# A change to a kernel

A Trainium2 kernel in raw Bass. Each change is traced through the code before it is run; then its result is given, and at the end why.

## The inputs

The reference program's inputs, by name, type and shape:

~~~text
x: float32 [128, 64, 256]
cond_2048: float32 [128, 512]
itok_S_0_1023: int32 [64]
mask_BxS_ik0: int32 [128, 64]
L0_cond_norm_scale: float32 [256]
L0_cond_norm_bias: float32 [256]
L0_cond_Wq: float32 [256, 256]
L0_cond_bq: float32 [256]
L0_cond_Wk: float32 [256, 256]
L0_cond_bk: float32 [256]
L0_cond_Wv: float32 [256, 256]
L0_cond_bv: float32 [256]
L0_cond_film_emb_W: float32 [512, 512]
L0_cond_film_emb_b: float32 [512]
L0_cond_film_norm_scale: float32 [256]
L0_cond_film_norm_bias: float32 [256]
L0_cond_film_out_W: float32 [256, 256]
L0_cond_film_out_b: float32 [256]
L1_cond_W_ada: float32 [512, 768]
L1_cond_b_ada: float32 [768]
L1_cond_gamma: float32 [256]
L1_cond_beta: float32 [256]
L1_cond_W_in: float32 [256, 1024]
L1_cond_conv_w: float32 [512, 1, 4]
L1_cond_conv_b: float32 [512]
L1_cond_W_xp: float32 [512, 96]
L1_cond_W_dt: float32 [64, 512]
L1_cond_b_dt: float32 [512]
L1_cond_A_log: float32 [512, 16]
L1_cond_D_param: float32 [512]
L1_cond_W_out: float32 [512, 256]
~~~

## The kernel

This version passes the check below. Parts that the changes do not touch are left out, as marked.

~~~python
from contextlib import ExitStack
import concourse.bass as bass
from concourse import mybir
ALU = mybir.AluOpType
ACT = mybir.ActivationFunctionType
AX = mybir.AxisListType
F32 = mybir.dt.float32
I32 = mybir.dt.int32
P = 128
BATCH, STEPS, D = 128, 64, 256
COND = 512
HEADS = 16
DH = D // HEADS
FB = D // P
TILES = BATCH * STEPS // P
SEQS = P // STEPS
DI, DS, DTR, TAPS = 512, 16, 64, 4
CB = DI // P
KC = COND // P
T = 4
CHUNKS = STEPS // T
TOK = T * P
ITEMS = DS * T
GROUP = 4
HALF = T // 2
BLOCK = GROUP * HALF
BLOCKS = ITEMS // BLOCK
HTOK = HALF * P
DECAY_BANKS = 4
ON_SCALAR = (1, 3, 5, 16, 26, 36, 45, 47, 49, 51, 53, 55, 57, 59, 61, 63)
RING = 8
LAG = 5
EPS = 1e-5
XRING = 10
AHEAD = 2
# ... lines 36 to 41 stand in the diff
    x_tok = x.rearrange("b t f -> (b t) f")
    mask_flat = mask.rearrange("b t -> (b t)")
    resid = nc.dram_tensor("resid", (BATCH * STEPS, D), F32, kind="Internal").ap()
    normed = nc.dram_tensor("normed", (BATCH * STEPS, D), F32, kind="Internal").ap()
    ssm_out = nc.dram_tensor("ssm_out", (BATCH, STEPS, D), F32, kind="Internal").ap()
    resid_seq = resid.rearrange("(b t) f -> b t f", t=STEPS)
    normed_seq = normed.rearrange("(b t) f -> b t f", t=STEPS)
    with ExitStack() as ctx:
        def sem(name):
            return ctx.enter_context(nc.semaphore(name))
        def sb(name, shape, stack=ctx, dt=F32):
            return stack.enter_context(nc.sbuf_tensor(name, shape, dt))
# ... lines 54 to 59 stand in the diff
        eye_sum = sb("eye_sum", [P, 2 * DS])
        w_out = sb("w_out", [P, CB, D])
        d_diag = sb("d_diag", [P, CB, P])
        decay_rate = sb("decay_rate", [P, CB, DS])
        taps = sb("taps", [P, CB, TAPS])
        col = sb("col", [P, 32])
        conv_bias, dt_bias, d_col = (col[:, 4 * i:4 * i + 4] for i in range(3))
        ns_col, nb_col, bk_col, fns_col, fnb_col = (col[:, 12 + 2 * i:14 + 2 * i] for i in range(5))
        fb_col = col[:, 22:26]
        mod_scale = sb("mod_scale", [P, D])
        mod_shift = sb("mod_shift", [P, D])
        mod_gate = sb("mod_gate", [P, D])
        attn_mem = ExitStack()
        xt = sb("xt", [P, XRING, D], attn_mem)
# ... lines 74 to 90 left out
        mask_i = sb("mask_i", [STEPS, P], attn_mem, I32)
        mask_f = sb("mask_f", [STEPS, P], attn_mem)
        keep = sb("keep", [P, TILES], attn_mem)
        order_i = sb("order_i", [1, STEPS], attn_mem, I32)
        order_f = sb("order_f", [1, 2, STEPS], attn_mem)
        mask_bc = sb("mask_bc", [P, MRING, P], attn_mem, I32)
# ... lines 97 to 108 left out
        kT = sb("kT", [P, 2, FB * SEQS, STEPS], attn_mem)
# ... lines 110 to 119 left out
        x1 = sb("x1", [P, 2, D], attn_mem)
        xh = sb("xh", [P, 2, D], attn_mem)
        attn_mem.close()
        ssm_mem = ExitStack()
        xg = sb("xg", [P, T, D], ssm_mem)
        hT = sb("hT", [P, FB, TOK], ssm_mem)
        raw = sb("raw", [P, CB, (TAPS - 1) * P + TOK], ssm_mem)
        tmp = sb("tmp", [P, CB, TOK], ssm_mem)
        dtrT = sb("dtrT", [P, TOK], ssm_mem)
        xs, dtT, dtx, zs = ([None, None] for _ in range(4))
        for par in range(2):
            xs[par] = sb(f"xs{par}", [P, CB, TOK], ssm_mem)
            dtT[par] = sb(f"dtT{par}", [P, CB, TOK], ssm_mem)
# ... lines 133 to 149 stand in the diff
        y_bank = bank[0:HALF]
        dec_bank = bank[2:2 + DECAY_BANKS]
        side_bank = bank[6:8]
        s_x = [sem(f"x_loaded{i}") for i in range(XRING)]
        s_mk = [sem(f"mask_row_loaded{i}") for i in range(MRING)]
        s_cols = sem("columns_loaded")
        s_attn_w = sem("attention_weights_loaded")
        s_cond = sem("conditioning_loaded")
        s_ssm_w = sem("mamba_weights_loaded")
        s_pool = sem("pool_constants")
        s_const = sem("constants_done")
        s_ve = sem("vector_setup")
        s_ae = sem("scalar_setup")
# ... lines 163 to 170 left out
        S = {n: sem(n) for n in names}
# ... lines 172 to 174 left out
        def apart(eng):
            eng.sem_inc(s_apart, 1)
        def later(eng, s, tile, need=1):
            eng.wait_ge(s, tile + need)
        def reuse(eng, s, tile, slots):
            if tile >= slots:
                eng.wait_ge(s, tile + (1 - slots))
        def attention_iterations(eng, iteration):
# ... lines 183 to 193 left out
        s_xs, s_zs = sem("xs_ready"), sem("zs_ready")
        s_softexp, s_dt = sem("softplus_steps"), sem("dt_ready")
        s_dtxT = sem("dt_times_x")
        s_decay = sem("decay_ready")
        s_turned = sem("decay_turned")
        s_kept = sem("state_decayed")
        s_state = sem("state_updated")
        s_scaled_p = sem("state_scaled_gpsimd")
        s_scaled_a = sem("state_scaled_scalar")
        s_summed = sem("scaled_state_summed")
        s_skip = sem("skip_term_added")
        s_gated = sem("y_gated")
        s_yo = sem("y_rows_ready")
# ... lines 207 to 214 stand in the diff
        s_log0 = sem("first_softplus_logs")
        s_carry0 = sem("first_conv_carry_vector")
        s_tap_v = sem("second_chunk_taps_added_vector")
        s_out = sem("out_stored")
        B1, B2, B3 = ITEMS, 2 * ITEMS, 3 * ITEMS
        def at(start, *slots):
            return tuple(start + s for s in slots)
        SLOTS = {"dtr": at(B1, 13, 14), "out1": at(B3, 9, 10, 11), "dt0": at(B1, 18), "z0": at(B1, 16, 17),
                 "bcT": at(B1, 20, 21), "dt1": at(B1, 23), "bc": at(B1, 24, 25), "z1": at(B1, 28, 29),
                 "dt2": at(B1, 27), "z2": at(B1, 32, 33), "dt3": at(B1, 31), "z3": at(B1, 35, 36),
                 "h0": at(0, 38), "h1": at(0, 39), "u0": at(0, 43, 44), "u1": at(0, 46, 48), "u2": at(0, 50, 52),
                 "u3": at(0, 54, 55), "out0": at(B2, 60, 61, 63),
                 "x0": at(B1, 57), "x1": at(B1, 59), "x2": at(B2, 2), "x3": at(B2, 5)}
# ... lines 228 to 230 left out
        MOVE_AFTER = {"dtr": 2, "bcT": 2}
        X_COPY = tuple(SLOTS[f"x{t}"][0] + 1 for t in range(T))
        MODULATE, CARRY, LN = at(0, 14, 18), B1 + 9, B1 + 36
        SOFTPLUS = at(B1, *range(39, 39 + 2 * CB))
        ROWS = {"out1": B3 + 12, "out0": B3 + 0}
        BODIES = range(CHUNKS + 1)
        FIRST = [(0, "h0"), (0, "h1"), (0, "u0"), (0, "u1"), (0, "u2"), (0, "u3"), (1, "h0"), (1, "h1"), (1, "u0"),
                 (1, "u1"), (0, "z0"), (0, "z1"), (0, "dtr"), (0, "dt0"), (0, "dt1"), (1, "u2"), (0, "dt2"), (0, "bcT"),
                 (0, "dt3"), (1, "u3"), (0, "bc"), (0, "z2"), (0, "z3"), (0, "x0"), (0, "x1")]
        FIRST_SIDES = [(k, job) for k, job in FIRST if job[0] != "z"]
        BY_VECTOR = [(k, job) for k, job in FIRST if (k, job) in ((1, "u2"), (1, "u3")) or job[0] == "z"]
        def chunk_at(c, i, position):
            k = c + 2 - position // ITEMS
            return k if position % ITEMS == i and 0 <= k < CHUNKS else None
        SEQUENCE = {(job, k): n for n, (k, job) in enumerate(FIRST_SIDES)}
        COMPLETED = {(job, k): n for n, (k, job) in enumerate(FIRST)}
        for c in BODIES:
            for i in range(ITEMS):
                for job in SLOTS:
                    first, last = chunk_at(c, i, SLOTS[job][0]), chunk_at(c, i, SLOTS[job][-1])
                    if first is not None:
                        SEQUENCE[job, first] = len(SEQUENCE)
# ... lines 253 to 256 left out
        def side_of(k, job):
            if job[0] == "z" and k == 0:
                return dec_bank[int(job[1])]
            return side_bank[side_turn(k, job)[0]]
        def filled(eng, k, job):
            eng.wait_ge(s_side_filled, COMPLETED[job, k] + 1)
        def moved(eng, k, job):
            b, turn = side_turn(k, job)
            eng.wait_ge(s_side_moved[b], turn + 1)
        def side_free(eng, k, job):
            b, turn = side_turn(k, job)
            if turn > 0:
                eng.wait_ge(s_side_moved[b], turn)
        def reached(eng, s, value):
            if value > 0:
                eng.wait_ge(s, value)
# ... lines 273 to 279 left out
        def taps_of(k):
            return POOL_TAPS if k != 1 else [(m, j) for m, j in POOL_TAPS if m >= HALF]
        def taps_to(k):
            return sum(len(taps_of(p)) for p in range(k))
        def taps_added(eng, k):
            eng.wait_ge(s_tapadd, taps_to(k + 1))
            if k == 1:
                eng.wait_ge(s_tap_v, HALF * (TAPS - 1))
        def softplus_steps(k):
            return k * (CB + 1) - (k > 0)
        def scanned(c):
            return 0 <= c < CHUNKS
        def item_of(i):
            block, k = i // BLOCK, i % BLOCK
            return block % (DS // GROUP) * GROUP + k % GROUP, block // (DS // GROUP) * HALF + k // GROUP
        def index_of(n, t):
# ... lines 296 to 318 stand in the diff
                eng.wait_ge(s_xh_out[q], 16 * TILES // 2 + 16)
        def mamba_sync(sp):
            attention_over(sp)
            sp.wait_ge(s_step, 5)
            def gather(c):
                for t in range(T):
                    row = sp.value_load(order[0:1, bass.ds(c * T + t, 1)], min_val=0, max_val=STEPS - 1)
                    sp.dma_start(gathered(c)[:, t:t + 1, :], normed_seq[:, bass.ds(row, 1), :]).then_inc(s_xg1 if c == 1 else s_xg, 16)
            gather(0)
            gather(1)
# ... lines 329 to 365 stand in the diff
        def mamba_gpsimd(gp):
# ... lines 367 to 372 stand in the diff
                    gp.tensor_tensor(gathered(c), gathered(c), mod_scale[:, None, :].to_broadcast([P, T, D]),
                                     ALU.mult).then_inc(s_modulated, 1)
                else:
                    gp.wait_ge(s_modulated, modulations(c) + 1)
                    gp.tensor_tensor(gathered(c), gathered(c), mod_shift[:, None, :].to_broadcast([P, T, D]),
                                     ALU.add).then_inc(s_modulated, 1)
            def scale_state(c, i):
                dst, h, cn = scaling(gp, c, i)
                apart(gp)
                gp.tensor_scalar(dst, h, cn, 1.0, ALU.mult, ALU.mult).then_inc(s_scaled_p, 1)
            def add_tap(k, which, step):
                m, j = POOL_TAPS[which]
                if (m, j) not in taps_of(k):
# ... lines 386 to 388 left out
                if step == 0:
                    if j == 0:
                        gp.wait_ge(s_tap0, k * CB + m + 1)
                    reached(gp, s_tapadd, done)
                    apart(gp)
                    gp.tensor_scalar(tap[:, :], raw[:, m, j * P:j * P + TOK], taps[:, m, j:j + 1], 1.0,
                                     ALU.mult, ALU.mult).then_inc(s_tapmul, 1)
                else:
                    gp.wait_ge(s_tapmul, done + 1 - len(POOL_TAPS))
                    gp.tensor_tensor(x, x, tap[:, :], ALU.add).then_inc(s_tapadd, 1)
            def softplus_times_x(k, m, step):
                v = dtT[k % 2][:, m, :]
                if step == 0:
                    gp.wait_ge(s_softexp, softplus_steps(k + 1))
                    gp.tensor_tensor(v, v, tmp[:, m, :], ALU.add).then_inc(s_dt, 1)
                else:
                    gp.wait_ge(s_dt, k * CB + m + 1)
                    gp.tensor_tensor(tmp[:, m, :], v, xs[k % 2][:, m, :], ALU.mult).then_inc(s_dtxT, 1)
            def carry(k):
                taps_added(gp, k)
                apart(gp)
# ... lines 410 to 417 stand in the diff
                        add_tap(k, step // 2, step % 2)
                k = chunk_at(c, i, CARRY)
                if k is not None:
                    carry(k)
                for step, position in enumerate(MODULATE):
                    k = chunk_at(c, i, position)
                    if k is not None:
                        modulate(k, step)
                for step, position in enumerate(SOFTPLUS):
                    k = chunk_at(c, i, position)
                    if k is not None:
                        softplus_times_x(k, step // 2, step % 2)
            gp.wait_ge(s_modulated, modulations(1))
            for step in range(2):
                modulate(1, step)
            for which, (m, j) in enumerate(POOL_TAPS):
                if m == HALF:
                    for step in range(2):
                        add_tap(1, which, step)
            for c in BODIES:
                for i in range(ITEMS):
                    slot(c, i)
        def mamba_tensor(pe):
# ... lines 441 to 443 left out
            def turn_decay(c, i):
                n, t = item_of(i)
                pe.wait_ge(s_decay, (c * BLOCKS + i // BLOCK) * GROUP * CB + n % GROUP * CB + CB)
                reached(pe, s_state, c * ITEMS + i + 1 - DECAY_BANKS)
                if c == 0 and i < DECAY_BANKS:
                    pe.wait_ge(s_z0, i + 1)
                for m in range(CB):
                    mm = pe.transpose(dec_bank[i % DECAY_BANKS][:, m * P:(m + 1) * P],
                                      decay[:, i // BLOCK % 2, n % GROUP, m, t % HALF * P:(t % HALF + 1) * P],
                                      ident[:, :])
                mm.then_inc(s_turned, 1)
            def sum_state(c, i):
                n, t = item_of(i)
                scaled_item(pe, c, i)
                for m in range(CB):
                    mm = pe.matmul(y_bank[t % HALF][:, m * P:(m + 1) * P], scaled[:, i % RING, m * P:(m + 1) * P],
# ... lines 460 to 462 left out
            def skip_term(c, t):
                if t == 0:
                    pe.wait_ge(s_xs, c + 1)
                reached(pe, s_gated, c * T + t - HALF + 1)
                for m in range(CB):
                    mm = pe.matmul(y_bank[t % HALF][:, m * P:(m + 1) * P], d_diag[:, m, :],
# ... lines 469 to 471 left out
            def fill(k, job, piece):
                pieces = len(SLOTS[job])
                side = side_of(k, job)
# ... lines 475 to 478 left out
                if kind == "out":
                    if piece == 0:
                        pe.wait_ge(s_gated, k * T + 2 * b + 2)
# ... lines 482 to 486 left out
                elif kind == "z":
                    mm = pe.matmul(side[:, :], w_in[:, piece, DI + b * P:DI + (b + 1) * P], hidden(k)[:, piece, :],
                                   start=(piece == 0), stop=(piece == FB - 1))
                elif kind == "h":
                    pe.wait_ge(s_modulated, FB + b + 1 if k == 0 else modulations(k + 1))
                    for t in range(T):
                        mm = pe.transpose(side[:, t * P:(t + 1) * P], gathered(k)[:, t, b * P:(b + 1) * P], ident[:, :])
                elif kind == "u":
                    if piece == 0:
                        moved(pe, k, "h1")
                    mm = pe.matmul(side[:, :], w_in[:, piece, b * P:(b + 1) * P], hidden(k)[:, piece, :],
# ... lines 498 to 504 left out
                elif kind == "bcT":
# ... lines 506 to 508 left out
                elif kind == "bc":
                    if piece == 0:
                        moved(pe, k, "bcT")
                    for t in (2 * piece, 2 * piece + 1):
                        mm = pe.matmul(side[:, t * 2 * DS:(t + 1) * 2 * DS], bcT[:, t * P:(t + 1) * P], eye_sum[:, :],
# ... lines 514 to 523 left out
            SKIPS = [index_of(0, t) + LAG - 1 for t in range(T)]
            def slot(c, i):
                if i + 2 < ITEMS:
                    if scanned(c):
                        turn_decay(c, i + 2)
                elif scanned(c + 1):
                    turn_decay(c + 1, i + 2 - ITEMS)
                if scanned(c) and i in SKIPS:
# ... lines 532 to 537 left out
                if i >= LAG and scanned(c):
                    sum_state(c, i - LAG)
                if i < LAG and scanned(c - 1):
                    sum_state(c - 1, i - LAG + ITEMS)
# ... lines 542 to 546 left out
            for c in BODIES:
                for i in range(ITEMS):
                    slot(c, i)
        def mamba_scalar(act):
            attention_over(act)
            act.wait_ge(s_ssm_w, 16 * 7)
            def make_decay(c, block, e):
                half, n, m = block // (DS // GROUP), block % (DS // GROUP) * GROUP + e // CB, e % CB
                reached(act, s_turned, c * ITEMS + (block - 2) * BLOCK + GROUP + e // CB + 1)
# ... lines 556 to 559 left out
            def move(k, job):
                filled(act, k, job)
                side = side_of(k, job)
                kind, b = (job[:-1], int(job[-1])) if job[-1].isdigit() else (job, 0)
                if kind == "z":
                    ins = act.activation(zs[k % 2][:, b, :], side[:, :], ACT.Copy)
                elif kind == "h":
                    ins = act.activation(hidden(k)[:, b, :], side[:, :], ACT.Copy)
                elif kind == "u":
# ... lines 569 to 572 left out
                    ins = act.activation(raw[:, b, (TAPS - 1) * P:], side[:, :], ACT.Copy)
                elif kind == "dtr":
                    ins = act.activation(dtrT[:, :], side[:, :], ACT.Copy)
                elif kind == "bcT":
                    ins = act.activation(bcT[:, :], side[:, :], ACT.Copy)
                elif kind == "bc":
                    ins = act.activation(bc[:, k % 2, :, :].rearrange("p a b -> p (a b)"),
                                         side[:, 0:T * 2 * DS], ACT.Copy)
                elif kind == "dt":
                    if b == 0:
                        reached(act, s_decay, (k - 1) * BLOCKS * GROUP * CB)
                    act.activation(dtT[k % 2][:, b, :], side[:, :], ACT.Relu, bias=dt_bias[:, b:b + 1])
                    ins = act.activation(tmp[:, b, :], side[:, :], ACT.Abs, bias=dt_bias[:, b:b + 1])
                ins.then_inc(s_side_moved[side_turn(k, job)[0]], 1)
                if kind == "u":
                    moved(act, k, job)
                    if b == 0:
                        reached(act, s_skip, (k - 1) * T)
# ... lines 591 to 604 left out
                if k == 0:
                    act.wait_ge(s_z0, CB)
                else:
                    for b in range(CB):
                        moved(act, k, f"z{b}")
                z = zs[k % 2][:, :, :].rearrange("p a b -> p (a b)")
                act.activation(z, z, ACT.Silu).then_inc(s_zs, 1)
            def softplus_log(k):
                act.wait_ge(s_softexp, softplus_steps(k) + CB)
                act.activation(flat, flat, ACT.Ln, bias=1.0).then_inc(s_softexp, 1)
            def slot(c, i):
                for e in (2 * (i % BLOCK), 2 * (i % BLOCK) + 1):
                    if i // BLOCK + 1 < BLOCKS:
                        if scanned(c):
# ... lines 619 to 627 stand in the diff
                    if k is not None and job[:3] != "out" and job[0] != "x":
                        move(k, job)
                for start, silu in ((SILU, silu_x), (SILU + B1, silu_z)):
                    k = chunk_at(c, i, start)
                    if k is not None:
                        silu(k)
                k = chunk_at(c, i, LN)
                if k is not None:
                    softplus_log(k)
            for k, job in FIRST:
                if job == "dtr":
                    silu_x(k)
                    act.activation(decay_rate[:, :, :], decay_rate[:, :, :], ACT.Exp).then_inc(s_prep_a, 1)
                    act.wait_ge(s_prep_a, 1)
# ... lines 642 to 650 left out
            for c in BODIES:
                for i in range(ITEMS):
                    slot(c, i)
            final_rows(act, 1)
        def mamba_vector(ve):
            attention_over(ve)
            def keep_state(c, i):
                n, t = item_of(i)
                h = state[:, n, :] if t % HALF == 0 else fresh[:, n % GROUP, :]
                ve.wait_ge(s_turned, c * ITEMS + i + 1)
                reached(ve, s_state, c * ITEMS + i + 1 - GROUP)
                ve.tensor_tensor(dec_bank[i % DECAY_BANKS][:, :], dec_bank[i % DECAY_BANKS][:, :], h, ALU.mult)\
                    .then_inc(s_kept, 1)
            def feed_state(c, i):
                n, t = item_of(i)
                if n == 0:
                    moved(ve, c, f"x{t}")
                ve.wait_ge(s_kept, c * ITEMS + i + 1)
                scaled_item(ve, c, i - (BLOCK if t % HALF == 0 else ITEMS // 2))
                ve.scalar_tensor_tensor(state_of(n, t), dtx[c % 2][:, t, :], bc[:, c % 2, t, n:n + 1],
                                        dec_bank[i % DECAY_BANKS][:, :], ALU.mult, ALU.add).then_inc(s_state, 1)
            def gate(c, t):
                if t == 0:
                    ve.wait_ge(s_zs, c + 1)
                ve.wait_ge(s_summed, c * ITEMS + index_of(DS - 1, t) + 1)
                z = zs[c % 2][:, :, t * P:(t + 1) * P]
                ve.tensor_tensor(z, y_bank[t % HALF][:, :].rearrange("p (a b) -> p a b", b=P), z, ALU.mult)\
                    .then_inc(s_gated, 1)
# ... lines 679 to 686 stand in the diff
                ve.sem_inc(s_yo, 1)
            def copy_x(k, t):
                filled(ve, k, f"x{t}")
                ve.tensor_copy(dtx[k % 2][:, t, :], side_of(k, f"x{t}")[:, :])\
                    .then_inc(s_side_moved[side_turn(k, f"x{t}")[0]], 1)
            def two_slots(c, i):
                if scanned(c):
                    keep_state(c, i)
                    keep_state(c, i + 1)
                for t in range(T):
                    if scanned(c - 1) and t >= HALF and i == index_of(0, t) + 2 - ITEMS // 2:
                        gate(c - 1, t)
                    if scanned(c) and t < HALF and i == index_of(0, t) + 2 + ITEMS // 2:
                        gate(c, t)
                if scanned(c):
# ... lines 702 to 705 left out
                for s in (i, i + 1):
                    for t in range(T):
# ... lines 708 to 714 left out
            def first_modulation():
                blocks = [xg[:, :, b * P:(b + 1) * P] for b in range(FB)]
                ve.wait_ge(s_xg, 16 * T)
                for b, g in enumerate(blocks):
                    ve.tensor_tensor(g, g, mod_scale[:, None, b * P:(b + 1) * P].to_broadcast([P, T, P]), ALU.mult)\
                        .then_inc(s_modulated, 1)
                for b, g in enumerate(blocks):
                    ve.wait_ge(s_modulated, b + 1)
                    ve.tensor_tensor(g, g, mod_shift[:, None, b * P:(b + 1) * P].to_broadcast([P, T, P]), ALU.add)\
                        .then_inc(s_modulated, 1)
            def first_taps(k, m, s_added):
                x = xs[k][:, m, :]
                ve.wait_ge(s_tap0, k * CB + m + 1)
                for j in range(TAPS - 1):
                    done = m * (TAPS - 1) + j
                    reached(ve, s_added, done)
                    ve.scalar_tensor_tensor(x, raw[:, m, j * P:j * P + TOK], taps[:, m, j:j + 1], x, ALU.mult, ALU.add)\
                        .then_inc(s_added, 1)
            def first_carry(m):
                ve.wait_ge(s_tapadd, (m + 1) * (TAPS - 1))
                ve.tensor_copy(raw[:, m, 0:(TAPS - 1) * P], raw[:, m, TOK:TOK + (TAPS - 1) * P]).then_inc(s_carry0, 1)
            def first_move(k, job):
                b, side = int(job[1]), side_of(k, job)
                filled(ve, k, job)
                if job[0] == "z":
                    ve.tensor_copy(zs[k][:, b, :], side[:, :]).then_inc(s_z0, 1)
                else:
# ... lines 742 to 745 left out
                    ve.tensor_scalar(xs[k][:, b, :], raw[:, b, (TAPS - 1) * P:], taps[:, b, TAPS - 1:TAPS],
                                     conv_bias[:, b:b + 1], ALU.mult, ALU.add).then_inc(s_tap0, 1)
            def first_softplus():
                for m in range(CB):
                    v = dtT[0][:, m, :]
                    ve.wait_ge(s_log0, m + 1)
                    ve.tensor_tensor(v, v, tmp[:, m, :], ALU.add).then_inc(s_dt, 1)
# ... lines 753 to 756 left out
            for m in range(CB):
                first_taps(0, m, s_tapadd)
                if m < HALF:
                    first_carry(m)
            for m in range(HALF, CB):
                first_carry(m)
            for m in range(HALF):
                first_taps(1, m, s_tap_v)
            for k, job in BY_VECTOR:
                if job == "z2":
                    first_softplus()
                first_move(k, job)
            copy_x(0, 0)
            ve.wait_ge(s_zeroed, 1)
# ... lines 771 to 782 stand in the diff
                for dst, src in ((ns_col, norm_scale), (nb_col, norm_bias), (bk_col, bk),
                                 (fns_col, film_norm_scale), (fnb_col, film_norm_bias), (fb_col, film_b),
                                 (conv_bias, conv_b), (dt_bias, b_dt), (d_col, D_param)):
                    sp.dma_start(dst, src.rearrange("(c p) -> p c", p=P)).then_inc(s_cols, 16)
            sp.dma_start(cond_s[:, :], cond).then_inc(s_cond, 16)
            sp.dma_start(film_w[:, :, :], film_W.rearrange("(c p) n -> p c n", p=P)).then_inc(s_cond, 16)
            sp.dma_start(ada_w[:, :, :], W_ada.rearrange("(c p) n -> p c n", p=P)).then_inc(s_cond, 16)
            sp.dma_start(b_mod[:, :], b_ada.rearrange("(a n) -> a n", a=1)).then_inc(s_cond, 16)
            sp.dma_start(gamma_bc[:, :], gamma.rearrange("(a n) -> a n", a=1).to_broadcast([P, D])).then_inc(s_cond, 16)
            sp.dma_start(beta_bc[:, :], beta.rearrange("(a n) -> a n", a=1).to_broadcast([P, D])).then_inc(s_cond, 16)
            sp.dma_start(mask_i[:, :], mask_flat.rearrange("(k p) -> k p", p=P)).then_inc(s_cond, 16)
            sp.dma_start(order_i[:, :], itok.rearrange("(a n) -> a n", a=1)).then_inc(s_cond, 16)
            for dst, src in ((w_qv[:, :, 0:D], Wq), (w_qv[:, :, D:2 * D], Wv), (w_k[:, :, :], Wk),
# ... lines 796 to 799 left out
            def load(k):
                reuse(sp, S["x1_ready"], k, XRING)
                apart(sp)
                sp.dma_start(xt[:, k % XRING, :], x_tok[k * P:(k + 1) * P, :]).then_inc(s_x[k % XRING], 16)
                reuse(sp, S["mneg_ready"], k, MRING)
                apart(sp)
# ... lines 806 to 808 left out
            def iteration(j, stages):
# ... lines 810 to 812 left out
                if 7 in stages:
                    k = j - 7
                    later(sp, S["xh_ready"], k)
                    apart(sp)
                    sp.dma_start(normed[k * P:(k + 1) * P, :], xh[:, k % 2, :]).then_inc(s_xh_out[k % 2], 16)
                if 6 in stages:
                    k = j - 6
                    later(sp, S["x1_ready"], k)
                    apart(sp)
                    sp.dma_start(resid[k * P:(k + 1) * P, :], x1[:, k % 2, :]).then_inc(s_x1_out[k % 2], 16)
                if j == 3:
                    for dst, src in ((w_in[:, :, :], W_in), (w_xp[:, :, :], W_xp), (w_out[:, :, :], W_out)):
# ... lines 825 to 832 left out
        def _(gp):
# ... lines 834 to 850 left out
            def iteration(j, stages):
                done = [n for n, stage in enumerate((1, 5, 7)) if stage in stages]
                if done:
                    p, n = (j - 1) % 2, slice(done[0], done[-1] + 1)
                    for norm in done:
                        later(gp, S[("x_meanvar", "y_meanvar", "x1_meanvar")[norm]], j - (1, 5, 7)[norm])
                    apart(gp)
                    gp.tensor_scalar(rstd[:, n, p, 1:2], mv[:, n, p, 1:2], EPS, None, ALU.add).then_inc(S["var_plus"], 1)
# ... lines 859 to 863 left out
                if 3 in stages:
# ... lines 865 to 867 left out
                    gp.tensor_tensor(kk, kk, krec[:, :, None].to_broadcast([P, FB * SEQS, STEPS]), ALU.mult)\
                        .then_inc(S["k_normed"], 1)
                if 5 in stages:
                    k = j - 5
                    reuse(gp, S["ynT_ready"], k, 1)
                    apart(gp)
                    normalise(yn[:, :], yt[:, :], 1, k % 2, "y_norm")
                if 7 in stages:
                    k = j - 7
                    gp.wait_ge(s_xh_out[k % 2], 16 * (k // 2) + 16)
                    apart(gp)
                    normalise(xh[:, k % 2, :], x1[:, k % 2, :], 2, k % 2, "xh_ready")
                if 0 in stages:
                    gp.wait_ge(s_mk[j % MRING], 16 * (j // MRING) + 16)
                    reuse(gp, S["k_biased"], j, MRING)
                    apart(gp)
                    gp.tensor_scalar(mneg[:, j % MRING, :], mask_bc[:, j % MRING, :], 1.0, -1e30,
                                     ALU.is_equal, ALU.mult).then_inc(S["mneg_ready"], 1)
                if 2 in stages:
# ... lines 887 to 889 left out
                    gp.tensor_tensor(x, x, b_fo[:, :], ALU.add).then_inc(S["x_biased"], 1)
# ... lines 891 to 893 left out
        def _(pe):
# ... lines 895 to 900 left out
            pe.transpose(bank[1][:, 0:TILES], mask_f[:, :], ident[0:STEPS, 0:STEPS]).then_inc(s_pe, 1)
# ... lines 902 to 915 left out
            def heads_product(k, q):
                rows = slice(q * STEPS, (q + 1) * STEPS)
# ... lines 918 to 921 left out
            def iteration(j, stages):
# ... lines 923 to 954 left out
                if 4 in stages:
# ... lines 956 to 958 left out
                    for i in range(4):
                        q, h = i // FB, i % FB
                        mm = pe.matmul(b_y[q * STEPS:(q + 1) * STEPS, h * P:(h + 1) * P],
                                       kq[:, k % 2, D + h * P + q * STEPS:D + h * P + (q + 1) * STEPS],
# ... lines 963 to 994 left out
        def _(act):
# ... lines 996 to 999 left out
            def iteration(j, stages):
                if 1 in stages:
# ... lines 1002 to 1004 left out
                    for c in range(FB):
                        ins = act.activation(xnT[:, k % 2, c, :], b_xT[:, c * P:(c + 1) * P], ACT.Identity,
                                             scale=ns_col[:, c:c + 1], bias=nb_col[:, c:c + 1])
                    ins.then_inc(S["xnT_ready"], 1)
# ... lines 1009 to 1026 left out
                if 5 in stages:
# ... lines 1028 to 1030 left out
                    for c in range(FB):
                        for q in range(SEQS):
                            a, b = c * P + q * STEPS, k * SEQS + q
                            ins = act.activation(fu[:, a:a + STEPS], b_ynT[:, a:a + STEPS], ACT.Identity,
                                                 scale=film_s[:, c, b:b + 1], bias=film_t[:, c, b:b + 1])
                    ins.then_inc(S["film_in"], 1)
# ... lines 1037 to 1042 left out
        def _(ve):
            for q in range(2):
                for stored in (s_x1_out[q], s_xh_out[q], s_y_out[q]):
                    ve.sem_inc(stored, 16)
            ve.wait_ge(s_ae, 1)
            ve.scalar_tensor_tensor(cond_t[:, :], cond_t[:, :], 1.0, cond_s[:, :], ALU.add, ALU.mult)\
                .then_inc(s_step, 1)
            ve.wait_ge(s_step, 1)
            ve.tensor_scalar(cond_s[:, :], cond_t[:, :], 0.5, None, ALU.mult).then_inc(s_ve, 1)
            ve.tensor_scalar(mask_f[:, :], mask_i[:, :], 1.0, None, ALU.not_equal).then_inc(s_ve, 1)
            ve.tensor_copy(order_f[:, 0, :], order_i[:, :]).then_inc(s_step, 1)
            ve.wait_ge(s_step, 2)
            ve.tensor_scalar(order_f[:, 1, :], order_f[:, 0, :], 0.0, float(STEPS), ALU.is_lt, ALU.mult)\
                .then_inc(s_step, 1)
            ve.wait_ge(s_step, 3)
            ve.tensor_tensor(order_f[:, 0, :], order_f[:, 0, :], order_f[:, 1, :], ALU.add).then_inc(s_step, 1)
# ... lines 1059 to 1064 stand in the diff
            ve.wait_ge(s_cols, 16 * 9)
            for m in range(CB):
                ve.tensor_scalar(d_diag[:, m, :], ident[:, :], d_col[:, m:m + 1], 1.0, ALU.mult, ALU.mult)\
                    .then_inc(s_prep, 1)
            ve.tensor_reduce(eye_sum[:, :], ident[:, :].rearrange("p (g e) -> p e g", e=2 * DS), AX.X, ALU.add)\
                .then_inc(s_prep, 1)
            ve.wait_ge(s_pe, 3)
            for c in range(FB):
                ve.tensor_scalar(film_s[:, c, :], bank[2][:, c * P:(c + 1) * P], fb_col[:, c:c + 1], 1.0,
                                 ALU.add, ALU.add).then_inc(s_step, 1)
                ve.tensor_scalar(film_t[:, c, :], bank[2][:, (2 + c) * P:(3 + c) * P], fb_col[:, 2 + c:3 + c], None,
                                 ALU.add).then_inc(s_step, 1)
            ve.wait_ge(s_step, 10)
            for c in range(FB):
                ve.scalar_tensor_tensor(film_t[:, c, :], film_s[:, c, :], fnb_col[:, c:c + 1], film_t[:, c, :],
                                        ALU.mult, ALU.add).then_inc(s_step, 1)
# ... lines 1081 to 1085 left out
            ve.scalar_tensor_tensor(mod_scale[:, :], bank[3][:, D:2 * D], 1.0, gamma_bc[:, :], ALU.add, ALU.mult)\
                .then_inc(s_step, 1)
            ve.scalar_tensor_tensor(mod_shift[:, :], bank[3][:, D:2 * D], 1.0, beta_bc[:, :], ALU.add, ALU.mult)\
# ... lines 1089 to 1091 left out
            ve.tensor_tensor(mod_shift[:, :], bank[3][:, 0:D], mod_shift[:, :], ALU.add).then_inc(s_step, 1)
# ... lines 1093 to 1099 left out
            def row_meanvar(norm, k, stats_done, used, meanvar_done):
                later(ve, S[stats_done], k)
                reuse(ve, S[used], k, 2)
                apart(ve)
# ... lines 1104 to 1106 left out
            def iteration(j, stages):
# ... lines 1108 to 1110 left out
                if 3 in stages:
                    later(ve, S["q_exp"], k3)
                    reuse(ve, S["q_rec"], k3, 1)
                    ve.tensor_reduce(qsum[:, :], by_head(qe[:, k3 % 2, :]), AX.X, ALU.add).then_inc(S["q_sum"], 1)
                    later(ve, S["k_exp"], k3)
                    reuse(ve, S["k_rec"], k3, 1)
                    ve.tensor_reduce(ksum[:, :], kT[:, k3 % 2, :, :], AX.X, ALU.add).then_inc(S["k_sum"], 1)
# ... lines 1118 to 1122 left out
                if 2 in stages:
# ... lines 1124 to 1126 left out
                    for c in range(FB):
                        ins = ve.scalar_tensor_tensor(kk[:, c * SEQS:(c + 1) * SEQS, :].rearrange("p a b -> p (a b)"),
                                                      b_kT[:, c * P:(c + 1) * P], bk_col[:, c:c + 1],
                                                      mneg[:, k2 % MRING, :], ALU.add, ALU.add)
                    ins.then_inc(S["k_biased"], 1)
# ... lines 1132 to 1134 left out
                if 1 in stages:
# ... lines 1136 to 1138 left out
                    apart(ve)
# ... lines 1140 to 1152 left out
                if 6 in stages:
                    later(ve, S["film_tanh"], k6)
                    reuse(ve, S["proj_ready"], k6, 1)
                    ve.scalar_tensor_tensor(fs[:, :, :].rearrange("p a b -> p (a b)"), fth[:, :], 1.0, fu[:, :],
                                            ALU.add, ALU.mult).then_inc(S["film_act"], 1)
                if 2 in stages:
                    later(ve, S["qv_ready"], k2)
                    reuse(ve, S["v_ready"], k2, 1)
                    ve.tensor_tensor(qv[:, :], b_qvp[:, :], b_qv[:, :], ALU.add).then_inc(S["qv_biased"], 1)
                if 2 in stages:
                    later(ve, S["k_max"], k2)
                    ve.tensor_tensor(kk, kk, kmax[:, :, None].to_broadcast([P, FB * SEQS, STEPS]), ALU.subtract)\
# ... lines 1165 to 1177 left out
                if 6 in stages:
                    later(ve, S["proj_ready"], k6)
                    ve.wait_ge(s_x1_out[k6 % 2], 16 * (k6 // 2) + 16)
                    reuse(ve, S["xh_ready"], k6, 2)
                    later(ve, S["x_biased"], k6)
                    ve.tensor_tensor(x1[:, k6 % 2, :], b_fo_ps[:, 0:D], xt[:, k6 % XRING, :], ALU.add)\
                        .then_inc(S["x1_ready"], 1)
                if 4 in stages:
                    later(ve, S["y_scaled"], k4)
                    row_stats(yt[:, :], 1, k4, "y_stats", "y_meanvar")
                if 6 in stages:
                    later(ve, S["x1_ready"], k6)
                    row_stats(x1[:, k6 % 2, :], 2, k6, "x1_stats", "x1_meanvar")
                if 4 in stages:
                    row_meanvar(1, k4, "y_stats", "y_norm", "y_meanvar")
# ... lines 1193 to 1198 stand in the diff
        'L0_cond_film_emb_W', 'L0_cond_film_emb_b', 'L0_cond_film_norm_scale', 'L0_cond_film_norm_bias',
        'L0_cond_film_out_W', 'L0_cond_film_out_b', 'L1_cond_W_ada', 'L1_cond_b_ada', 'L1_cond_gamma',
        'L1_cond_beta', 'L1_cond_W_in', 'L1_cond_conv_w', 'L1_cond_conv_b', 'L1_cond_W_xp', 'L1_cond_W_dt',
        'L1_cond_b_dt', 'L1_cond_A_log', 'L1_cond_D_param', 'L1_cond_W_out']
_OUTS = [((BATCH, STEPS, D), 'float32')]
def kernel(**inputs):
    import numpy as _np
    import concourse.bacc as _bacc
    from concourse import mybir as _mybir
    from concourse.bass_utils import run_bass_kernel_spmd as _run
    nc = _bacc.Bacc("TRN2", target_bir_lowering=False, num_devices=1, dynamic_dma_scratch_size=8192)
    arrays, args = {}, []
    for name in _INS:
# ... lines 1212 to 1219 left out
    got = tuple(r.results[0][f"out_{i}_dram"] for i in range(len(_OUTS)))
    return got[0]
~~~

## The check

Each version is built for the chip and then run in the instruction-level simulator with its race detector on. The run must end, and the outputs must be finite and agree with the reference within bounds. A version can fail by a data race, a semaphore race, a deadlock, NaN or inf, wrong values, a read of memory that it has not written, or a refusal by the build. The simulator fills memory that was never written with NaN and refuses most reads of bytes that still belong to an earlier tile.

## Change 1, to the kernel above

~~~diff
--- before.py
+++ after.py
@@ -36,6 +36,10 @@
 MRING = 4
 STAGES = 8
 FIN = 8
+LATE = 3 * HALF
+STAGE = 2
+STAGES_IN = STEPS // STAGE
+ON_SCALAR_LAST = tuple(sorted(ON_SCALAR + (12, 20, 24, 28, 30, 32, 38, 40, 44)))
 def build(nc, x, cond, itok, mask, norm_scale, norm_bias, Wq, bq, Wk, bk, Wv, bv,
           film_W, film_b, film_norm_scale, film_norm_bias, film_out_W, film_out_b,
           W_ada, b_ada, gamma, beta, W_in, conv_w, conv_b, W_xp, W_dt, b_dt, A_log, D_param, W_out, out):
@@ -54,6 +58,7 @@
         ident = sb("ident", [P, P])
         ones_row = sb("ones_row", [1, P])
         order = sb("order", [1, STEPS], dt=I32)
+        late_order = sb("late_order", [1, STEPS], dt=I32)
         w_in = sb("w_in", [P, FB, 2 * DI])
         w_xp = sb("w_xp", [P, CB, DTR + 2 * DS])
         w_dt = sb("w_dt", [P, DI])
@@ -133,17 +138,16 @@
             dtx[par] = sb(f"dtx{par}", [P, T, DI], ssm_mem)
             zs[par] = sb(f"zs{par}", [P, CB, TOK], ssm_mem)
         bc = sb("bc", [P, 2, T, 2 * DS], ssm_mem)
-        tap = sb("tap", [P, TOK], ssm_mem)
-        bcT = sb("bcT", [P, TOK], ssm_mem)
+        tap_bcT = sb("tap_bcT", [P, 2, TOK], ssm_mem)
+        tap, bcT = tap_bcT[:, 0, :], tap_bcT[:, 1, :]
         decay = sb("decay", [P, 2, GROUP, CB, HTOK], ssm_mem)
         scaled = sb("scaled", [P, RING, DI], ssm_mem)
         state = sb("state", [P, DS, DI], ssm_mem)
         fresh = sb("fresh", [P, GROUP, DI], ssm_mem)
-        yo = sb("yo", [P, 2, 2, D], ssm_mem)
+        yo = sb("yo", [P, T, D], ssm_mem)
         ssm_mem.close()
         end_mem = ExitStack()
         fin_r = sb("fin_r", [P, STEPS, D], end_mem)
-        fin_y = sb("fin_y", [P, STEPS, D], end_mem)
         end_mem.close()
         bank = [ctx.enter_context(nc.psum_tensor(f"bank{i}", [P, 512], F32)) for i in range(8)]
         b_xT, b_qvp, b_kT, b_kq, b_at, b_y, b_ynT, b_fo_ps = bank
@@ -207,8 +211,12 @@
         s_y_out = [sem(f"y_rows_stored{i}") for i in range(2)]
         s_prep = sem("mamba_constants")
         s_prep_a = sem("mamba_constants_scalar")
-        s_fin_r = sem("final_resid_loaded")
-        s_fin_y = [sem(f"final_y_loaded{i}") for i in range(STEPS // FIN)]
+        s_fin_r = [sem(f"final_resid_loaded{i}") for i in range(STEPS // FIN)]
+        s_staged = [sem(f"early_rows_staged{i}") for i in range(2)]
+        s_early = sem("early_rows_added_gpsimd")
+        s_late0 = sem("late_rows_zeroed_in_dram")
+        s_late_zero = sem("late_zero_row")
+        s_late_order = sem("late_order_steps")
         s_sum = sem("final_sum")
         s_zeroed = sem("state_zeroed")
         s_z0 = sem("first_z_copied")
@@ -296,23 +304,39 @@
             return (t // HALF * (DS // GROUP) + n // GROUP) * BLOCK + t % HALF * GROUP + n % GROUP
         def state_of(n, t):
             return fresh[:, n % GROUP, :] if t % HALF == 0 else state[:, n, :]
-        def scalings(on_scalar, i):
-            return sum((k in ON_SCALAR) == on_scalar for k in range(i))
+        def on_scalar_of(c):
+            return ON_SCALAR_LAST if c == CHUNKS - 1 else ON_SCALAR
+        def scalings(on_scalar, c, i):
+            return sum((k in on_scalar_of(c)) == on_scalar for k in range(i))
         def scaled_item(eng, c, i):
             if i < 0:
                 c, i = c - 1, i + ITEMS
             if c < 0:
                 return
-            on_scalar = i in ON_SCALAR
+            on_scalar = i in on_scalar_of(c)
             eng.wait_ge(s_scaled_a if on_scalar else s_scaled_p,
-                        c * scalings(on_scalar, ITEMS) + scalings(on_scalar, i) + 1)
+                        c * scalings(on_scalar, 0, ITEMS) + scalings(on_scalar, c, i) + 1)
         def scaling(eng, c, i):
             n, t = item_of(i)
-            if scalings(i in ON_SCALAR, i) == 0:
+            if scalings(i in on_scalar_of(c), c, i) == 0:
                 moved(eng, c, "bc")
             eng.wait_ge(s_state, c * ITEMS + i + 1)
             reached(eng, s_summed, c * ITEMS + i + 1 - RING)
             return scaled[:, i % RING, :], state_of(n, t), bc[:, c % 2, t, DS + n:DS + n + 1]
+        def stored_before(k, q):
+            return 16 + 16 * min(k, CHUNKS - 1 - q)
+        def yo_rows(k, q):
+            late_first = 1 + (k - (CHUNKS - 1)) * T + HALF * q + LATE - T
+            if late_first > 0:
+                return late_rows[:, late_first:late_first + HALF, :]
+            return yo[:, HALF * q:HALF * q + HALF, :]
+        late_rows = w_in[:, :, :].rearrange("p a (r f) -> p (a r) f", f=D)
+        stage = [tap_bcT[:, b, :].rearrange("p (r f) -> p r f", f=D) for b in range(2)]
+        EARLY_SLOTS = tuple(8 + g * 52 // STAGES_IN for g in range(STAGES_IN))
+        def loaded_order(table, first, count, engine, most):
+            return nc.values_load_multi_w_load_instructions(
+                table[0:1, first:first + count], engines=[engine], min_val=0, max_val=most,
+                skip_runtime_bounds_check_because="VectorE has clamped the table to this range")[1]
         def attention_over(eng):
             for q in range(2):
                 eng.wait_ge(s_x1_out[q], 16 * TILES // 2 + 16)
@@ -329,37 +353,50 @@
             filled(sp, 0, "h1")
             apart(sp)
             gather(2)
+            sp.wait_ge(s_zeroed, 2)
+            apart(sp)
+            for a, b in ((STEPS - LATE, STEPS - T), (STEPS - T, STEPS)):
+                sp.dma_start(ssm_out[:, a:b, :], yo[:, 0:b - a, :]).then_inc(s_late0, 16)
             def store_rows(c, q):
                 sp.wait_ge(s_yo, c * 2 + q + 1)
                 apart(sp)
-                sp.dma_start(ssm_out[:, bass.ds(c * T + 2 * q, 2), :], yo[:, q, :, :]).then_inc(s_y_out[q], 16)
+                sp.dma_start(ssm_out[:, bass.ds(c * T + 2 * q, 2), :], yo_rows(c, q)).then_inc(s_y_out[q], 16)
+            def stage_rows():
+                sp.wait_ge(s_late0, 32)
+                for q in range(2):
+                    sp.wait_ge(s_y_out[q], stored_before(CHUNKS, q))
+                filled(sp, CHUNKS - 1, "bc")
+                for g in range(STAGES_IN):
+                    if g * STAGE % FIN == 0:
+                        rows_f = loaded_order(order, g * STAGE, FIN, mybir.EngineType.SP, STEPS - 1)
+                    rows_g = rows_f[g * STAGE % FIN:][:STAGE]
+                    reached(sp, s_early, g - 1)
+                    apart(sp)
+                    for r in range(STAGE):
+                        sp.dma_start(stage[g % 2][:, r:r + 1, :], ssm_out[:, bass.ds(rows_g[r], 1), :])\
+                            .then_inc(s_staged[g % 2], 16)
             def prefetch_resid():
                 sp.wait_ge(s_state, (CHUNKS - 1) * ITEMS)
                 sp.wait_ge(s_summed, (CHUNKS - 1) * ITEMS)
                 moved(sp, CHUNKS - 1, "x3")
                 for g in range(STEPS // FIN):
                     sp.dma_start(fin_r[:, g * FIN:(g + 1) * FIN, :], resid_seq[:, g * FIN:(g + 1) * FIN, :])\
-                        .then_inc(s_fin_r, 16)
+                        .then_inc(s_fin_r[g], 16)
             for c in BODIES:
-                if scanned(c - 1):
+                if scanned(c - 1) and c - 1 < CHUNKS - 2:
                     store_rows(c - 1, 1)
                 if c == CHUNKS - 1:
                     prefetch_resid()
+                    stage_rows()
                 if c + 3 < CHUNKS:
                     filled(sp, c + 2, "h1")
                     apart(sp)
                     gather(c + 3)
-                if scanned(c):
+                if scanned(c) and c < CHUNKS - 1:
                     store_rows(c, 0)
             final_rows(sp, 0)
             sp.wait_ge(s_out, 16 * (STEPS // FIN))
         def final_rows(eng, first):
-            for q in range(2):
-                eng.wait_ge(s_y_out[q], 16 * CHUNKS + 16)
-            for g in range(first, STEPS // FIN, 2):
-                for t in range(g * FIN, (g + 1) * FIN):
-                    row = eng.value_load(order[0:1, t:t + 1], min_val=0, max_val=STEPS - 1)
-                    eng.dma_start(fin_y[:, t:t + 1, :], ssm_out[:, bass.ds(row, 1), :]).then_inc(s_fin_y[g], 16)
             for g in range(first, STEPS // FIN, 2):
                 eng.wait_ge(s_sum, g + 1)
                 eng.dma_start(out[:, g * FIN:(g + 1) * FIN, :], fin_r[:, g * FIN:(g + 1) * FIN, :]).then_inc(s_out, 16)
@@ -367,6 +404,14 @@
             attention_over(gp)
             gp.memset(raw[:, :, 0:(TAPS - 1) * P], 0.0).then_inc(s_carried, 1)
             gp.memset(state[:, :, :], 0.0).then_inc(s_zeroed, 1)
+            gp.memset(yo[:, :, :], 0.0).then_inc(s_zeroed, 1)
+            def add_early(g):
+                gp.wait_ge(s_fin_r[g * STAGE // FIN], 16)
+                gp.wait_ge(s_staged[g % 2], 16 * STAGE * (g // 2 + 1))
+                if g == 0:
+                    gp.memset(late_rows[:, 0:1, :], 0.0).then_inc(s_late_zero, 1)
+                acc = fin_r[:, g * STAGE:(g + 1) * STAGE, :]
+                gp.tensor_tensor(acc, acc, stage[g % 2], ALU.add).then_inc(s_early, 1)
             def modulate(c, step):
                 if step == 0:
                     gp.wait_ge(s_xg1 if c == 1 else s_xg, max(c, 1) * 16 * T)
@@ -410,8 +455,11 @@
                 gp.tensor_copy(raw[:, :, 0:(TAPS - 1) * P], raw[:, :, TOK:TOK + (TAPS - 1) * P])\
                     .then_inc(s_carried, 1)
             def slot(c, i):
-                if scanned(c) and i not in ON_SCALAR:
+                if scanned(c) and i not in on_scalar_of(c):
                     scale_state(c, i)
+                for g in range(STAGES_IN):
+                    if c == CHUNKS - 1 and i == EARLY_SLOTS[g]:
+                        add_early(g)
                 for step, position in enumerate(POOL_TAP_SLOTS):
                     k = chunk_at(c, i, position)
                     if k is not None:
@@ -619,9 +667,9 @@
                             make_decay(c, i // BLOCK + 1, e)
                     elif scanned(c + 1):
                         make_decay(c + 1, 0, e)
-                if i < 2 and scanned(c - 1) and i - 2 + ITEMS in ON_SCALAR:
+                if i < 2 and scanned(c - 1) and i - 2 + ITEMS in on_scalar_of(c - 1):
                     scale_state(c - 1, i - 2 + ITEMS)
-                if i >= 2 and scanned(c) and i - 2 in ON_SCALAR:
+                if i >= 2 and scanned(c) and i - 2 in on_scalar_of(c):
                     scale_state(c, i - 2)
                 for job in SLOTS:
                     k = chunk_at(c, i, SLOTS[job][-1] + MOVE_AFTER.get(job, 1))
@@ -679,8 +727,12 @@
             def rows(k, job):
                 q = int(job[-1])
                 filled(ve, k, job)
-                ve.wait_ge(s_y_out[q], k * 16 + 16)
-                ve.tensor_tensor(yo[:, q, :, :], side_of(k, job)[:, :].rearrange("p (a b) -> p a b", b=D),
+                if k == 0:
+                    ve.wait_ge(s_late0, 32)
+                if k == CHUNKS - 1 or (k, q) == (CHUNKS - 2, 1):
+                    filled(ve, CHUNKS - 1, "z3")
+                ve.wait_ge(s_y_out[q], stored_before(k, q))
+                ve.tensor_tensor(yo_rows(k, q), side_of(k, job)[:, :].rearrange("p (a b) -> p a b", b=D),
                                  mod_gate[:, None, :].to_broadcast([P, 2, D]), ALU.mult)\
                     .then_inc(s_side_moved[side_turn(k, job)[0]], 1)
                 moved(ve, k, job)
@@ -771,12 +823,15 @@
             for c in BODIES:
                 for i in range(0, ITEMS, 2):
                     two_slots(c, i)
-            ve.wait_ge(s_fin_r, 16 * (STEPS // FIN))
+            ve.wait_ge(s_early, STAGES_IN)
+            ve.wait_ge(s_late_zero, 1)
+            ve.wait_ge(s_yo, 2 * CHUNKS)
             for g in range(STEPS // FIN):
-                rows_g = slice(g * FIN, (g + 1) * FIN)
-                ve.wait_ge(s_fin_y[g], 16 * FIN)
-                ve.tensor_tensor(fin_r[:, rows_g, :], fin_r[:, rows_g, :], fin_y[:, rows_g, :], ALU.add)\
-                    .then_inc(s_sum, 1)
+                late = loaded_order(late_order, g * FIN, FIN, mybir.EngineType.DVE, LATE)
+                for r in range(FIN):
+                    row = fin_r[:, g * FIN + r:g * FIN + r + 1, :]
+                    ins = ve.tensor_tensor(row, row, late_rows[:, bass.ds(late[r], 1), :], ALU.add)
+                ins.then_inc(s_sum, 1)
         @block.sync
         def _(sp):
             with nc.allow_non_contiguous_dma(reason="short per-feature vectors"):
@@ -1059,6 +1114,11 @@
             ve.wait_ge(s_step, 4)
             ve.tensor_scalar(order[:, :], order_f[:, 0, :], 0.0, float(STEPS - 1), ALU.max, ALU.min)\
                 .then_inc(s_step, 1)
+            ve.tensor_scalar(order_f[:, 1, :], order_f[:, 0, :], float(STEPS - 1), float(LATE + 1 - STEPS), ALU.min, ALU.add)\
+                .then_inc(s_late_order, 1)
+            ve.wait_ge(s_late_order, 1)
+            ve.tensor_scalar(late_order[:, :], order_f[:, 1, :], 0.0, float(LATE), ALU.max, ALU.min)\
+                .then_inc(s_late_order, 1)
             ve.wait_ge(s_pe, 2)
             ve.tensor_copy(keep[:, :], bank[1][:, 0:TILES]).then_inc(s_step, 1)
             ve.wait_ge(s_pool, 7)
@@ -1193,6 +1253,7 @@
                 if 6 in stages:
                     row_meanvar(2, k6, "x1_stats", "xh_ready", "x1_meanvar")
             attention_iterations(ve, iteration)
+            ve.wait_ge(s_late_order, 2)
             mamba_vector(ve)
 _INS = ['x', 'cond_2048', 'itok_S_0_1023', 'mask_BxS_ik0', 'L0_cond_norm_scale', 'L0_cond_norm_bias',
         'L0_cond_Wq', 'L0_cond_bq', 'L0_cond_Wk', 'L0_cond_bk', 'L0_cond_Wv', 'L0_cond_bv',
~~~

### Trace

1. Hunks in order.
 - Constants LATE=6, STAGE=2, STAGES_IN=32, and ON_SCALAR_LAST.
 - `late_order` is a new int32 table.
 - `tap` and `bcT` become halves of `tap_bcT`; `yo` becomes [P,T,D]; `fin_y` is gone.
 - `s_fin_r` becomes eight semaphores. New: `s_staged`, `s_early`, `s_late0`, `s_late_zero`, `s_late_order`.
 - `scalings` depends on the chunk. New: `stored_before`, `yo_rows`, `late_rows` (over `w_in`), `stage` (over `tap_bcT`).
 - SP zeroes DRAM rows 58..63, stages rows, and drops three stores: (14,1), (15,0), (15,1).
 - GpSimd memsets `yo` and adds the staged rows into `fin_r`.
 - ScalarE uses `on_scalar_of`.
 - VectorE `rows` writes `yo_rows`, and a final loop adds late rows by dynamic index.
 - VectorE builds `late_order`.

2. Late indexing. `late_first = 1 + (k-15)*4 + 2q + 2`. (14,0) gives -1, so `yo`; (14,1) gives 1; (15,0) gives 3; (15,1) gives 5. Steps 58..63 land in late rows 1..6. `w_in` holds 2*1024 columns, which is 8 rows of 256, so rows 0..6 fit. `late_order` = clamp(min(order,63)-57, 0, 6): step 57 gives 0, 58 gives 1, 63 gives 6. The two clamps are separated by `wait_ge(s_late_order, 1)`. Each output is resid + early + late, with the absent part zero. The values agree.

3. Does DRAM hold zeros for rows 58..63? Memset of `yo` raises `s_zeroed` to 2; SP waits for 2, then stores [58,60) and [60,64), each +16 on `s_late0`. VectorE's first write to `yo` (k=0) waits for 32, as does `stage_rows`. Both hazards are closed. The older `wait_ge(s_zeroed, 1)` needs the state memset, which GpSimd issues first; each core takes its instructions in order, so the first increment is that memset's.

4. Store counts. q=0 stores chunks 0..14: 16+15*16=256. q=1 stores 0..13: 16+14*16=240. `stored_before(16,0)`=256 and `stored_before(16,1)`=240. At k=14,q=1: 240. At k=3: 64, which is 16 plus three stores. All can be met, and each demands every earlier store.

5. Scaling counts. Chunk 15 alone uses the longer tuple. `c * scalings(on_scalar, 0, ITEMS)` counts earlier chunks with the old tuple, and the second term counts within the current chunk. The issuing conditions on GpSimd and ScalarE use the same `on_scalar_of`. The counts match.

6. Is `w_in` free when late rows are written? The last weight use is z3 of chunk 15. `rows` waits `filled(ve, CHUNKS - 1, "z3")` for (14,1) and chunk 15. GpSimd's zero memset follows `s_fin_r[0]`, whose load follows the x3 copy of chunk 15, later on the PE than z3. That is closed.

7. Is the stage memory free? `stage[1]` is `bcT`, last read by the bc products of chunk 15; `filled(sp, CHUNKS - 1, "bc")` covers it. `stage[0]` is `tap`, whose last add precedes silu_x and hence dtr of chunk 15, before bc. Reuse: g=2 waits `s_early` >= 1, g=31 waits 30. `s_staged` receives 32 per group and `add_early(g)` waits 32*(g//2+1); the next group of that parity is not issued before the add. Closed.

8. What did the dropped stores wait for? In the body loop the old order at c=15 was `store_rows(14, 1)`, then `prefetch_resid()`. The store begins with `sp.wait_ge(s_yo, c * 2 + q + 1)`, here 30, which means `rows(14, "out1")` is finished. Now `c - 1 < CHUNKS - 2` is 14 < 14, false, so that wait no longer stands in front of `prefetch_resid`. SP's last `s_yo` wait is the one for (14,0), 29.

9. What does the prefetch overwrite? `fin_r` begins where the ssm stack began. In bytes per partition: xg 4096, hT 4096, raw 4*896*4=14336, tmp 8192, dtrT 2048, sum 32768. Then par 0: xs 8192, dtT 8192, dtx 8192, zs 8192, sum 65536. `fin_r` is 64*256*4=65536. Its group 7 (8 rows, 8192 bytes) is exactly `zs[0]`, bytes 57344..65535. Removing `fin_y` does not move `fin_r`.

10. Who still uses `zs[0]` then? Chunk 14 has parity 0. `index_of(0,2)`=32 and `index_of(0,3)`=36, so `gate(14,2)` and `gate(14,3)` run in body 15 at i=2 and i=6; each writes its result into `zs[0]`. The out1 job is `at(B3, 9, 10, 11)`; `chunk_at` gives k=c-1, so the PE fills out1 of chunk 14 in body 15 at slots 9..11, after `s_gated` >= 14*4+4=60. Its matmul lines are left out, but `gate` has no other destination and `fill` waits on `s_gated`, so it consumes the gated values.

11. Do the remaining prefetch waits cover that? `s_state` >= 960: states of chunk 14 finished. `s_summed` >= 960: y sums finished, before gating. `moved(sp, 15, "x3")`: x3 is B2+5, filled in body 15 at slot 5 and copied at slot 6. In `two_slots(15,6)` the printed gate loop precedes the part that can copy x3, so the gates may be covered. The out1 fill stands at slots 9..11, later in the PE's stream than x3, and its move is at slot 12. No listed wait reaches it.

12. Could another path order the group 7 load after the out1 matmuls? `stage_rows` and its waits come after the eight `dma_start` calls, and `apart` is only an increment. No wait stands between the group loads. The Trainium skill's page on DMA bandwidth and descriptors gives a DMA order only through semaphores the issuing sequencer waits on. So the write of `fin_r[:, 56:64, :]` and the PE's reads of `zs[0]` are unordered. Earlier 1 MiB loads may delay group 7 beyond slot 11, but that is timing, not a dependency.

13. Remaining places. The final loop waits `s_early` 32, `s_late_zero` 1 and `s_yo` 32 before reading; rows of `fin_r` are distinct and `s_sum` rides the last of eight in-order adds. `add_early` at slots 8..58 depends on x3 at slot 6, so no cycle appears. Operands are fp32 in SBUF, legal for GpSimd. The body of `values_load_multi_w_load_instructions` is unseen and not judged.

14. Weighing: indices, counts and the new overlays hold. The one fault is the vanished wait for `s_yo` >= 30 ahead of the prefetch, leaving the residual load of group 7 unordered with the output matmuls of chunk 14 that read `zs[0]`. It is present in every schedule as a missing order, and a race detector should meet it in body 15 before any wrong value would show. The forecast is a data race.

Verdict before the run: it fails with a data race (chance of passing: 12 in 100).

### Result

The version failed with a data race.

~~~text
RaceCondition: Single-core race (core 0)
WRITE(fin_r) without proper synchronization with prior op READ(zs0) which is PE instruction #10690, but this WRITE is only synchronized with PE instructions through #10651. The current op is SDMA packets on HWDGE queue of SP (qSPDynamicHW) engines 0,1,2,3,4,5,6,7,8,9,10,11,12,13,14,15 (#389 on engine 0).
Prior Instruction I-23765 :  PE Matmult out=[dt.float32@bank7_set:[[512, 128], [1, 256]]] in=[dt.float32@w_out_set+512:[[1024, 128], [1, 256]], dt.float32@zs0_set+1280:[[2048, 128], [1, 128]]] start_tensor_calc=False stop_tensor_calc=False tile_size=(128, 128) tile_position=(0, 0) 
Current Instruction I-1867 :  SP DMACopy out=[dt.float32@fin_r_set+14336:[[16384, 128], [1, 2048]]] in=[dt.float32@resid_set+14336:[[16384, 128], [1, 2048]]] queue=qSPDynamicHW mode=Copy oob_is_err=True cce_op=AluOpType.bypass single_packet=False ant_dge_precooked=True  update:S[final_resid_loaded7]+=16
~~~

## Trying a fix

Steps 8 to 12 found this fault: the write is the group 7 load into fin_r (queue entry #389), and PE #10690, an out1 matmul, reads zs0 beyond the covered #10651. Prefetch must wait for s_yo >= 30, as the dropped store did; the final sum already waits for 32.

~~~diff
--- before.py
+++ after.py
@@ -377,4 +377,5 @@
                             .then_inc(s_staged[g % 2], 16)
             def prefetch_resid():
+                sp.wait_ge(s_yo, 2 * (CHUNKS - 1))
                 sp.wait_ge(s_state, (CHUNKS - 1) * ITEMS)
                 sp.wait_ge(s_summed, (CHUNKS - 1) * ITEMS)
~~~

The thirtieth increment of s_yo follows the fill of out1 of chunk 14, so the load follows every reader of zs[0]. The new risk is a cycle: GpSimd stops in add_early(0) at slot 8 of body 15 until slot 12's rows finish. Up to there the printed waits need at most scaled item 6 of that chunk, issued before slot 8. Left-out lines and faults behind this one remain the risk. Chance of passing: 82 in 100.

The patched version passed the check.

The run confirms that this wait closes the race, and the check reports no second fault; the patched version was not run on a chip. It cures the fault with more order than needed. "Prefetch must wait for s_yo >= 30" is too strong: `filled(sp, CHUNKS - 2, "out1")` before group 7 would cover the matmuls. All eight loads, and so `add_early(0)`, now wait for the rows, although the message names only the group 7 load.

## Why change 1 failed

The deciding rule comes from the Trainium skill's page "DMA: Bandwidth & Descriptors": DMA engines do not wait on semaphores, and any such wait happens on the issuing sequencer before it dispatches the DMA. Before the change, `sp.wait_ge(s_yo, c * 2 + q + 1)` inside `store_rows(14, 1)` protected the loads as well as the store. A chip has the same gap: a load landing early replaces gated values with residual rows. Whether timing would hide it was not run.

The trace in hindsight. The forecast was right. Step 8 decided it, by listing the wait that left with the dropped store, and steps 9 to 12 then predicted the message's pair. Recounted, these numbers hold: 32768 + 24576 = 57344; `s_gated` 14*4+4 = 60; store counts 256 and 240; late rows 1, 3, 5; slots 8 to 58.

Step 7's order for `tap`, "precedes silu_x and hence dtr", rests on left-out lines. So do the out1 operands in step 10, which the message supplies, and the place of the x3 copy in `two_slots` in step 11. The patched version keeps the overlays of steps 6 and 7, so the check raised nothing against them.

To carry over. When an instruction is removed together with its waits, list those waits and check every later instruction of that engine that may have relied on them. Where a later one writes memory that overlays older buffers, check it byte range by byte range against the earlier reads and writes of those bytes.
